# Macaron FFN–mixer–FFN kernel: placement of the next pass's head steps in the looped schedule, build-time order assertions, and placement of the GpSimd spread-table build

A Trainium2 kernel in raw Bass, reviewed for correctness before it was run.

## The reference

~~~python
import numpy as np
import jax
import jax.numpy as jnp
def _softmax(x, axis=-1):
    return jax.nn.softmax(x, axis=axis)
def _gelu(x):
    return jax.nn.gelu(x, approximate=True)
def _silu(x):
    return jax.nn.silu(x)
def _sigmoid(x):
    return jax.nn.sigmoid(x)
def _layernorm(x, axis=-1, eps=1e-05):
    m = jnp.mean(x, axis=axis, keepdims=True)
    v = jnp.var(x, axis=axis, keepdims=True)
    return (x - m) / jnp.sqrt(v + eps)
def _scatter_add(tgt, idx, src, axis=0):
    return tgt.at[idx].add(src)
def _segment_sum(src, seg, n):
    return jax.ops.segment_sum(src, seg, n)
kernel_name = 'mk_macaron_d1_jaxref_r8_c2c39a'
def setup_inputs(seed: int=0):
    np.random.seed(seed)
    _w = jnp.asarray
    def _L0_attn_setup():
        import jax, jax.numpy as jnp
        import numpy as np
        from jax import lax
        D_MODEL, D_STATE, D_CONV, EXPAND = (128, 16, 4, 2)
        D_INNER = EXPAND * D_MODEL
        DT_RANK = (D_MODEL + 15) // 16
        B, T = (4, 256)
        def _causal_depthwise_conv(xb, conv_w, conv_b):
            inp = xb.transpose(0, 2, 1)
            ker = conv_w[:, None, :]
            dn = lax.conv_dimension_numbers(inp.shape, ker.shape, ('NCH', 'OIH', 'NCH'))
            out = lax.conv_general_dilated(inp, ker, window_strides=(1,), padding=[(D_CONV - 1, 0)], dimension_numbers=dn, feature_group_count=D_INNER)
            return (out + conv_b[None, :, None]).transpose(0, 2, 1)
        key = jax.random.key(seed)
        ks = jax.random.split(key, 10)
        s = lambda fan_in: 1.0 / np.sqrt(fan_in)
        return {'x': jax.random.normal(ks[0], (B, T, D_MODEL), dtype=jnp.float32), 'in_proj_w': jax.random.normal(ks[1], (D_MODEL, 2 * D_INNER), dtype=jnp.float32) * s(D_MODEL), 'conv_w': jax.random.normal(ks[2], (D_INNER, D_CONV), dtype=jnp.float32) * s(D_CONV), 'conv_b': jax.random.normal(ks[3], (D_INNER,), dtype=jnp.float32) * 0.1, 'x_proj_w': jax.random.normal(ks[4], (D_INNER, DT_RANK + 2 * D_STATE), dtype=jnp.float32) * s(D_INNER), 'dt_proj_w': jax.random.normal(ks[5], (DT_RANK, D_INNER), dtype=jnp.float32) * s(DT_RANK), 'dt_proj_b': jax.random.normal(ks[6], (D_INNER,), dtype=jnp.float32) * 0.1, 'A_log': jax.random.normal(ks[7], (D_INNER, D_STATE), dtype=jnp.float32) * 0.5, 'D_param': jnp.ones((D_INNER,), dtype=jnp.float32), 'out_proj_w': jax.random.normal(ks[8], (D_INNER, D_MODEL), dtype=jnp.float32) * s(D_INNER)}
    _L0_attn_in = _L0_attn_setup()
    def _L0_ffn_setup():
        import jax, jax.numpy as jnp
        import numpy as np
        B, S, D, E, K = (2, 256, 128, 8, 2)
        H = 4 * D
        key = jax.random.key(seed)
        ks = jax.random.split(key, 6)
        x = jax.random.normal(ks[0], (B, S, D), dtype=jnp.float32)
        lim_g = np.sqrt(6.0 / (D + E)).astype(np.float32)
        W_gate = jax.random.uniform(ks[1], (D, E), minval=-lim_g, maxval=lim_g, dtype=jnp.float32)
        lim1 = np.sqrt(1.0 / D).astype(np.float32)
        lim2 = np.sqrt(1.0 / H).astype(np.float32)
        W1 = jax.random.uniform(ks[2], (E, D, H), minval=-lim1, maxval=lim1, dtype=jnp.float32)
        b1 = jax.random.uniform(ks[3], (E, H), minval=-lim1, maxval=lim1, dtype=jnp.float32)
        W2 = jax.random.uniform(ks[4], (E, H, D), minval=-lim2, maxval=lim2, dtype=jnp.float32)
        b2 = jax.random.uniform(ks[5], (E, D), minval=-lim2, maxval=lim2, dtype=jnp.float32)
        return {'x': x, 'W_gate': W_gate, 'W1': W1, 'b1': b1, 'W2': W2, 'b2': b2}
    _L0_ffn_in = _L0_ffn_setup()
    _d = {'L0_attn_x': _L0_attn_in['x'], 'L0_attn_in_proj_w': _L0_attn_in['in_proj_w'], 'L0_attn_conv_w': _L0_attn_in['conv_w'], 'L0_attn_conv_b': _L0_attn_in['conv_b'], 'L0_attn_x_proj_w': _L0_attn_in['x_proj_w'], 'L0_attn_dt_proj_w': _L0_attn_in['dt_proj_w'], 'L0_attn_dt_proj_b': _L0_attn_in['dt_proj_b'], 'L0_attn_A_log': _L0_attn_in['A_log'], 'L0_attn_D_param': _L0_attn_in['D_param'], 'L0_attn_out_proj_w': _L0_attn_in['out_proj_w'], 'L0_ffn_W_gate': _L0_ffn_in['W_gate'], 'L0_ffn_W1': _L0_ffn_in['W1'], 'L0_ffn_b1': _L0_ffn_in['b1'], 'L0_ffn_W2': _L0_ffn_in['W2'], 'L0_ffn_b2': _L0_ffn_in['b2']}
    _x0 = _d['L0_attn_x']
    _d['L0_attn_x'] = jax.random.normal(jax.random.fold_in(jax.random.key(seed), 1), (4, 512, 128), dtype=_x0.dtype)
    del _x0
    return _d
def reference(L0_attn_x, L0_attn_in_proj_w, L0_attn_conv_w, L0_attn_conv_b, L0_attn_x_proj_w, L0_attn_dt_proj_w, L0_attn_dt_proj_b, L0_attn_A_log, L0_attn_D_param, L0_attn_out_proj_w, L0_ffn_W_gate, L0_ffn_W1, L0_ffn_b1, L0_ffn_W2, L0_ffn_b2):
    def _L0_attn_ref(x, in_proj_w, conv_w, conv_b, x_proj_w, dt_proj_w, dt_proj_b, A_log, D_param, out_proj_w):
        import jax, jax.numpy as jnp
        import numpy as np
        from jax import lax
        D_MODEL, D_STATE, D_CONV, EXPAND = (128, 16, 4, 2)
        D_INNER = EXPAND * D_MODEL
        DT_RANK = (D_MODEL + 15) // 16
        B, T = (4, 256)
        def _causal_depthwise_conv(xb, conv_w, conv_b):
            inp = xb.transpose(0, 2, 1)
            ker = conv_w[:, None, :]
            dn = lax.conv_dimension_numbers(inp.shape, ker.shape, ('NCH', 'OIH', 'NCH'))
            out = lax.conv_general_dilated(inp, ker, window_strides=(1,), padding=[(D_CONV - 1, 0)], dimension_numbers=dn, feature_group_count=D_INNER)
            return (out + conv_b[None, :, None]).transpose(0, 2, 1)
        xz = x @ in_proj_w
        xb, z = jnp.split(xz, 2, axis=-1)
        xb = jax.nn.silu(_causal_depthwise_conv(xb, conv_w, conv_b))
        proj = xb @ x_proj_w
        dt = jax.nn.softplus(proj[..., :DT_RANK] @ dt_proj_w + dt_proj_b)
        b = proj[..., DT_RANK:DT_RANK + D_STATE]
        c = proj[..., DT_RANK + D_STATE:]
        a = -jnp.exp(A_log)
        def step(state, ts):
            u_t, dt_t, b_t, c_t = ts
            da = jnp.exp(dt_t[:, :, None] * a)
            dbu = dt_t[:, :, None] * b_t[:, None, :] * u_t[:, :, None]
            state = da * state + dbu
            y_t = jnp.einsum('bds,bs->bd', state, c_t)
            return (state, y_t)
        state0 = jnp.zeros((x.shape[0], D_INNER, D_STATE), dtype=x.dtype)
        to_t = lambda v: jnp.swapaxes(v, 0, 1)
        _, ys = lax.scan(step, state0, (to_t(xb), to_t(dt), to_t(b), to_t(c)))
        y = jnp.swapaxes(ys, 0, 1)
        y = (y + D_param * xb) * jax.nn.silu(z)
        return y @ out_proj_w
    def _L0_ffn_ref(x, W_gate, W1, b1, W2, b2):
        import jax, jax.numpy as jnp
        import numpy as np
        B, S, D, E, K = (2, 256, 128, 8, 2)
        H = 4 * D
        gate = jnp.einsum('bsd,de->bse', x, W_gate)
        kth = jax.lax.top_k(gate, K)[0][..., -1:]
        mask = jax.nn.softmax(jnp.where(gate >= kth, gate, -jnp.inf), axis=-1)
        h = jax.nn.relu(jnp.einsum('bsd,edh->bseh', x, W1) + b1)
        y = jnp.einsum('bseh,ehd->bsed', h, W2) + b2
        return (y * mask[..., None]).mean(axis=-2)
    x = L0_attn_x
    x = x + 0.5 * _L0_ffn_ref(_layernorm(x, axis=-1), L0_ffn_W_gate, L0_ffn_W1, L0_ffn_b1, L0_ffn_W2, L0_ffn_b2)
    x = x + _L0_attn_ref(_layernorm(x, axis=-1), L0_attn_in_proj_w, L0_attn_conv_w, L0_attn_conv_b, L0_attn_x_proj_w, L0_attn_dt_proj_w, L0_attn_dt_proj_b, L0_attn_A_log, L0_attn_D_param, L0_attn_out_proj_w)
    x = x + 0.5 * _L0_ffn_ref(_layernorm(x, axis=-1), L0_ffn_W_gate, L0_ffn_W1, L0_ffn_b1, L0_ffn_W2, L0_ffn_b2)
    return x
_drawn_inputs = setup_inputs
def setup_inputs(seed=0):
    import zlib
    import numpy as np
    out = dict(_drawn_inputs(seed))
    spreads = {'L0_attn_D_param': (1.0, 0.2)}
    factors = {'L0_ffn_W_gate': 3.018, 'L0_ffn_W1': 3.243, 'L0_ffn_b1': 26.881, 'L0_ffn_b2': 8.0}
    for name, (base, spread) in spreads.items():
        noise = np.random.default_rng([zlib.crc32(name.encode()), seed]).standard_normal(out[name].shape)
        drawn = base * np.exp(spread * noise) if base else spread * noise
        out[name] = jnp.asarray(drawn.astype(out[name].dtype))
    for name, factor in factors.items():
        out[name] = (out[name] * factor).astype(out[name].dtype)
    return out
~~~

## The kernel before

This version passed the check below.

~~~python
from contextlib import ExitStack
import concourse.bass as bass
from concourse import mybir
def macaron_kernel(nc, x, in_proj_w, conv_w, conv_b, x_proj_w, dt_proj_w, dt_proj_b, A_log, D_param,
                   out_proj_w, W_gate, W1, b1, W2, b2, ident_in, out):
    f32, f32r = mybir.dt.float32, mybir.dt.float32r
    ALU, ACT, AX = mybir.AluOpType, mybir.ActivationFunctionType, mybir.AxisListType
    P = 128
    B, T, D = x.shape
    TT = T // P
    E, _, H = W1.shape
    HT = H // P
    UNITS = E * HT
    DI = conv_w.shape[0]
    NH = DI // P
    TAPS = conv_w.shape[1]
    S = A_log.shape[1]
    R = dt_proj_w.shape[0]
    EPS = 1e-5
    FFN_SCALE = 0.5 / E
    ctx = ExitStack()
    with ctx:
        def sb(name, shape, dt=f32):
            return ctx.enter_context(nc.sbuf_tensor(name, shape, dt))
        def sem(name):
            return ctx.enter_context(nc.semaphore(name))
        ident = sb("ident", [P, P])
        w1_hi = sb("w1_hi", [P, E, H], f32r)
        w1_lo = sb("w1_lo", [P, E, H], f32r)
        w2 = sb("w2", [P, E, HT, D])
        VECS = UNITS + 3 * NH
        vec_rows = sb("vec_rows", [VECS, P])
        vec_cols = sb("vec_cols", [P, VECS])
        b2_sb = sb("b2_sb", [E, D])
        w_gate = sb("w_gate", [P, E])
        in_hi = sb("in_hi", [P, 2 * DI], f32r)
        in_lo = sb("in_lo", [P, 2 * DI], f32r)
        conv_sb = sb("conv_sb", [P, NH, TAPS])
        conv_half = sb("conv_half", [P, NH, TAPS])
        convb_half = sb("convb_half", [P, NH])
        xproj_sb = sb("xproj_sb", [P, NH, 2 * S + R])
        dtw_sb = sb("dtw_sb", [2 * S + R, DI])
        alog_sb = sb("alog_sb", [P, NH, S])
        aexp_sb = sb("aexp_sb", [P, NH, S])
        a_neg = sb("a_neg", [P, NH, S])
        convb_sb, dtb_sb, dskip_sb = (vec_cols[:, UNITS + i * NH:UNITS + (i + 1) * NH] for i in range(3))
        outp_sb = sb("outp_sb", [P, NH, D])
        outp_half = sb("outp_half", [P, NH, D])
        spread = sb("spread", [4 * S, 2 * S, P], f32r)
        neg_half = sb("neg_half", [P, TT])
        unused = sb("unused", [P, 1])
        xres = sb("xres", [P, B, TT, D])
        f_stat = sb("f_stat", [P, TT, 6])
        f_mv = sb("f_mv", [P, TT, 2])
        f_var = sb("f_var", [P, TT])
        f_rstd = sb("f_rstd", [P, TT])
        f_norm = sb("f_norm", [P, TT, D])
        f_xT = sb("f_xT", [P, T])
        f_xhi = sb("f_xhi", [P, T], f32r)
        f_xlo = sb("f_xlo", [P, T], f32r)
        gate = sb("gate", [P, TT, E])
        top = sb("top", [P, TT, 8])
        gshift = sb("gshift", [P, TT, E])
        gkeep = sb("gkeep", [P, TT, E])
        gexp = sb("gexp", [P, TT, E])
        gsum = sb("gsum", [P, TT])
        grec = sb("grec", [P, TT])
        mask = sb("mask", [P, TT, E])
        maskT = sb("maskT", [E, T])
        mask_bc = sb("mask_bc", [P, E, T])
        NHB = 4
        hid = sb("hid", [P, NHB, T])
        y_part = sb("y_part", [P, 2, T])
        y_sum = sb("y_sum", [P, T])
        m_stat = sb("m_stat", [P, TT, 6])
        m_mv = sb("m_mv", [P, TT, 2])
        m_var = sb("m_var", [P, TT])
        m_rstd = sb("m_rstd", [P, TT])
        m_xhi = sb("m_xhi", [P, T], f32r)
        m_xlo = sb("m_xlo", [P, T], f32r)
        xpad = sb("xpad", [P, NH, TAPS - 1 + T])
        zg = sb("zg", [P, 2, NH, T])
        u = sb("u", [P, 2, NH, T])
        conv = sb("conv", [P, NH, T])
        conv_th = sb("conv_th", [P, NH, T])
        bc = sb("bc", [4 * S, T], f32r)
        dt_low = sb("dt_low", [2 * S + R, T])
        dt = sb("dt", [P, NH, T])
        dtu = sb("dtu", [P, NH, T])
        decay = sb("decay", [P, 2, NH, T])
        inject = sb("inject", [P, 2, NH, T])
        state = sb("state", [P, 2, NH, T])
        read = sb("read", [P, 2, NH, T])
        y_ssm = sb("y_ssm", [P, NH, T])
        z_th, dt_lin, dt_abs = conv_th, conv, conv_th
        w1_stage = [buf[:, i, :, :].rearrange("p h t -> p (h t)")[:, j * H:(j + 1) * H]
                    for buf in (decay, inject) for i in range(2) for j in range(NH * T // H)]
        in_stage = state[:, 0, 0, 0:2 * DI]
        m_norm = conv[:, :, :].rearrange("p h (q d) -> p (h q) d", d=D)
        mask_dram = nc.dram_tensor("mask_dram", (3, E, T), f32).ap()
        def pb(name):
            return ctx.enter_context(nc.psum_tensor(name, [P, T], f32))
        z_ps = [pb("z_ps0"), pb("z_ps1")]
        ye_ps = [pb("ye_ps0"), pb("ye_ps1")]
        fs_ps = pb("fs_ps")
        ms_ps = pb("ms_ps")
        b_ps = pb("b_ps")
        c_ps = pb("c_ps")
        ld_x = [sem(f"ld_x{b}") for b in range(B)]
        ld_w1 = [sem(f"ld_w1_{e}") for e in range(E)]
        ld_w2 = [sem(f"ld_w2_{i}") for i in range(4)]
        ld_small = sem("ld_small")
        ld_mix = sem("ld_mix")
        w1_hi_done = sem("w1_hi_done")
        w1_lo_done = sem("w1_lo_done")
        vec_turned = sem("vec_turned")
        vec_ready = sem("vec_ready")
        const_set = sem("const_set")
        spread_set = sem("spread_set")
        mix_prep = sem("mix_prep")
        mix_exp = sem("mix_exp")
        mix_split = sem("mix_split")
        x_written = sem("x_written")
        f_ln, f_pow = sem("f_ln"), sem("f_pow")
        f_turned, f_copied, f_hi, f_lo = sem("f_turned"), sem("f_copied"), sem("f_hi"), sem("f_lo")
        f_gated, f_route, f_exp = sem("f_gated"), sem("f_route"), sem("f_exp")
        f_bias = sem("f_bias")
        f_mturned, f_mcopied = sem("f_mturned"), sem("f_mcopied")
        mask_out, mask_in = sem("mask_out"), [sem(f"mask_in{c}") for c in range(E // 2)]
        f_up, f_relu, f_down = sem("f_up"), sem("f_relu"), sem("f_down")
        f_scaled, f_added, f_back = sem("f_scaled"), sem("f_added"), sem("f_back")
        m_ln, m_pow = sem("m_ln"), sem("m_pow")
        m_turned, m_hi, m_lo = sem("m_turned"), sem("m_hi"), sem("m_lo")
        m_inproj, m_evac, m_conv, m_tanh = sem("m_inproj"), sem("m_evac"), sem("m_conv"), sem("m_tanh")
        m_gz, m_u, m_xproj, m_bchi, m_bclo = sem("m_gz"), sem("m_u"), sem("m_xproj"), sem("m_bchi"), sem("m_bclo")
        m_dtproj, m_soft, m_dt, m_dtu = sem("m_dtproj"), sem("m_soft"), sem("m_dt"), sem("m_dtu")
        m_B, m_C, m_decay, m_inject = sem("m_B"), sem("m_C"), sem("m_decay"), sem("m_inject")
        m_scan, m_read, m_sum = sem("m_scan"), sem("m_read"), sem("m_sum")
        m_y, m_outproj = sem("m_y"), sem("m_outproj")
        stored = sem("stored")
        def pass_steps(n, head, last=False):
            steps = []
            for i in range(UNITS):
                steps.append(("F", i, n))
                if n > 0 and i == 2:
                    steps.append(("F", ("scale", E - 1), n - 1))
                if n > 0 and i == 3:
                    steps.append(("F", ("add", E - 1), n - 1))
                if n > 0 and i == 6:
                    steps.append(("F", "epi", n - 1))
                if i % HT == 2 and i > HT:
                    steps.append(("F", ("scale", i // HT - 1), n))
                if i % HT == 3 and i > 2 * HT:
                    steps.append(("F", ("add", i // HT - 1), n))
                steps += [("F", name, n + 1) for name, at in head.items() if at == i]
            steps.append(("F", "tail", n))
            if last:
                steps += [("F", ("scale", E - 1), n), ("F", ("add", E - 1), n), ("F", "epi", n)]
            else:
                steps.append(("F", "split", n + 1))
            return steps
        HEAD = dict(ln=8, turn=12, gate=14, route=15, mask=21, bias=23)
        LATE_HEAD = dict(ln=22, turn=25, gate=27, route=27, mask=31, bias=31)
        FIRST = [("F", s, 0) for s in ("ln", "turn", "split")]
        for st in pass_steps(0, HEAD):
            FIRST.append(st)
            if st[1] == 0:
                FIRST += [("F", "gate", 0), ("F", "route", 0)]
            if st[1] == 2:
                FIRST.append(("F", "mask", 0))
            if st[1] == 3:
                FIRST.append(("F", "bias", 0))
        LOOP_F = [st for n in (1, 2, 3) for st in pass_steps(n, HEAD if n < 3 else LATE_HEAD)]
        LAST = pass_steps(1, {}, last=True)
        M_PLAN = [(None, 7), ("ln", 0, 3), ("turn", 0, 2)]
        M_PLAN += [(("inproj", j), 0, 1) for j in range(2 * NH)] + [("conv", 0, 4), ("xproj", 0, 1),
                                                                    ("dtproj", 0, 2), ("soft", 0, 2)]
        EARLY = {S - 6: ["ln"], S - 5: ["turn"], S - 4: [("inproj", 0)], S - 3: [("inproj", 1)],
                 S - 2: [("inproj", 2)], S - 1: [("inproj", 3), "conv"]}
        for st in range(S):
            M_PLAN += [(st, 0, 1.5)] + [(name, 1, 0) for name in EARLY.get(st, [])]
        M_PLAN += [("xproj", 1, 1), ("gather", 0, 1), ("dtproj", 1, 1), ("epi", 0, 1), ("soft", 1, 2)]
        M_PLAN += [(st, 1, 1.7) for st in range(S)] + [("gather", 1, 1), ("epi", 1, 0)]
        def weave():
            steps, at, units = [], 0, 0
            for name, *place in M_PLAN:
                if name is not None:
                    steps.append(("M", name, place[0]))
                units += place[-1]
                while at < len(LOOP_F) and not (isinstance(LOOP_F[at][1], int)
                                                and UNITS * (LOOP_F[at][2] - 1) + LOOP_F[at][1] >= int(units)):
                    steps.append(LOOP_F[at])
                    at += 1
            return steps + LOOP_F[at:]
        LOOP = weave()
        LOOP_PASSES = 3
        WRITES = ("bias", "epi")
        def written(steps, upto=None):
            return sum(st[1] in WRITES for st in steps[:upto])
        def run(step_f, step_m, fori):
            for i, (_, st, n) in enumerate(FIRST):
                step_f(st, n, n, n % 3, written(FIRST, i))
            with fori(0, 2) as k:
                for i, (kind, st, n) in enumerate(LOOP):
                    w = None
                    if st in WRITES or st == "ln":
                        w = k * written(LOOP) + (written(FIRST) + written(LOOP, i))
                    if kind == "F":
                        b = k * -1 + n if 1 <= n <= 3 else k * 3
                        step_f(st, k * LOOP_PASSES + n, b, n % 3, w)
                    else:
                        step_m(st, k * 2 + n, n, w)
            for i, (_, st, n) in enumerate(LAST):
                step_f(st, 2 * B - 2 + n, B - 2 + n, n % 3, written(FIRST) + 2 * written(LOOP) + written(LAST, i))
        def at_start(g):
            return isinstance(g, int) and g == 0
        block = ctx.enter_context(nc.Block())
        @block.sync
        def _(sp):
            xv = x.rearrange("b (t p) d -> b p t d", p=P)
            ov = out.rearrange("b (t p) d -> b p t d", p=P)
            sp.dma_start(xres[:, 0, :, :], xv[0]).then_inc(ld_x[0], 16)
            sp.dma_start(ident[:, :], ident_in).then_inc(ld_small, 16)
            sp.dma_start(w_gate[:, :], W_gate).then_inc(ld_small, 16)
            sp.dma_start(vec_rows[0:UNITS, :], b1.rearrange("e (h p) -> (e h) p", p=P)).then_inc(ld_small, 16)
            for i, v in enumerate((conv_b, dt_proj_b, D_param)):
                sp.dma_start(vec_rows[UNITS + i * NH:UNITS + (i + 1) * NH, :],
                             v.rearrange("(h p) -> h p", p=P)).then_inc(ld_small, 16)
            sp.dma_start(b2_sb[:, :], b2).then_inc(ld_small, 16)
            for e in range(E):
                sp.dma_start(w1_stage[e], W1[e]).then_inc(ld_w1[e], 16)
                if e % 2 == 1:
                    sp.dma_start(w2[:, e - 1:e + 1, :, :],
                                 W2[e - 1:e + 1].rearrange("e (h p) d -> p e h d", p=P)).then_inc(ld_w2[e // 2], 16)
            for b in range(1, B):
                sp.dma_start(xres[:, b, :, :], xv[b]).then_inc(ld_x[b], 16)
            sp.dma_start(in_stage, in_proj_w).then_inc(ld_mix, 16)
            sp.dma_start(conv_sb[:, :, :], conv_w.rearrange("(h p) k -> p h k", p=P)).then_inc(ld_mix, 16)
            xpv = x_proj_w.rearrange("(h p) r -> p h r", p=P)
            sp.dma_start(xproj_sb[:, :, 0:2 * S], xpv[:, :, R:R + 2 * S]).then_inc(ld_mix, 16)
            sp.dma_start(xproj_sb[:, :, 2 * S:], xpv[:, :, 0:R]).then_inc(ld_mix, 16)
            sp.dma_start(dtw_sb[2 * S:, :], dt_proj_w).then_inc(ld_mix, 16)
            sp.dma_start(alog_sb[:, :, :], A_log.rearrange("(h p) s -> p h s", p=P)).then_inc(ld_mix, 16)
            sp.dma_start(outp_sb[:, :, :], out_proj_w.rearrange("(h p) d -> p h d", p=P)).then_inc(ld_mix, 16)
            def step_f(st, g, b, r, w):
                if st != "mask":
                    return
                sp.wait_ge(f_mcopied, g + 1)
                sp.dma_start(mask_dram[r], maskT[:, :]).then_inc(mask_out, 16)
                for c in range(E // 2):
                    if c == 0:
                        sp.wait_ge(mask_out, 16 * g + 16)
                    elif not at_start(g):
                        sp.wait_ge(f_scaled, E * g - (E - 2 * c - 2))
                    sp.dma_start(mask_bc[:, 2 * c:2 * c + 2, :].rearrange("p e t -> p (e t)"),
                                 mask_dram[r, 2 * c:2 * c + 2, :].rearrange("e t -> (e t)").partition_broadcast(P))\
                        .then_inc(mask_in[c], 16)
            run(step_f, lambda *_: None, sp.Fori)
            for b in range(B):
                total = written(FIRST) + 2 * written(LOOP) + written(LAST)
                sp.wait_ge(x_written, total if b == B - 1 else total - 1)
                sp.dma_start(ov[b], xres[:, b, :, :]).then_inc(stored, 16)
            sp.wait_ge(stored, 16 * B)
        @block.gpsimd
        def _(pool):
            nc.gpsimd.memset(neg_half[:, :], -0.5).then_inc(const_set, 1)
            nc.gpsimd.memset(xpad[:, :, 0:TAPS - 1], 0.0).then_inc(const_set, 1)
            pool.wait_ge(ld_small, 112)
            pool.wait_ge(const_set, 2)
            for r in (0, 2 * S):
                if r:
                    pool.wait_ge(spread_set, 1)
                src = ident[r:r + 2 * S, r:r + 2 * S].unsqueeze(2).to_broadcast([2 * S, 2 * S, P])
                nc.gpsimd.tensor_copy(spread[r:r + 2 * S, :, :], src).then_inc(spread_set, 1)
            pool.wait_ge(spread_set, 2)
            def step_f(st, g, b, r, w):
                if st == "ln":
                    pool.wait_ge(f_ln, 4 * g + 3)
                    nc.gpsimd.tensor_tensor(f_rstd[:, :], f_var[:, :], neg_half[:, :], ALU.pow).then_inc(f_pow, 1)
                if isinstance(st, tuple) and st[0] == "add":
                    add(g, st[1])
            def add(g, e):
                pool.wait_ge(f_scaled, E * g + e + 1)
                if e >= 2:
                    pool.wait_ge(f_added, (E - 1) * g + e - 1)
                nc.gpsimd.tensor_tensor(y_sum[:, :], y_sum[:, :], y_part[:, e % 2, :], ALU.add).then_inc(f_added, 1)
            def step_m(st, m, h2, w):
                if st == "ln":
                    pool.wait_ge(m_ln, 4 * m + 3)
                    nc.gpsimd.tensor_tensor(m_rstd[:, :], m_var[:, :], neg_half[:, :], ALU.pow).then_inc(m_pow, 1)
                if isinstance(st, int) and st >= 1:
                    pool.wait_ge(m_read, S * m + st + 1)
                    if st >= 2:
                        pool.wait_ge(m_sum, (S - 1) * m + st - 1)
                    nc.gpsimd.tensor_tensor(y_ssm[:, :, :], y_ssm[:, :, :], read[:, st % 2, :, :], ALU.add)\
                        .then_inc(m_sum, 1)
            run(step_f, step_m, pool.Fori)
        @block.scalar
        def _(act):
            act.wait_ge(vec_turned, 1)
            nc.scalar.copy(vec_cols[:, :], fs_ps[:, 0:VECS]).then_inc(vec_ready, 1)
            def w1_high(e):
                act.wait_ge(ld_w1[e], 16)
                nc.scalar.copy(w1_hi[:, e, :], w1_stage[e]).then_inc(w1_hi_done, 1)
            def mixer_weights():
                act.wait_ge(ld_mix, 112)
                nc.scalar.copy(in_hi[:, :], in_stage).then_inc(mix_exp, 1)
                nc.scalar.activation(aexp_sb[:, :, :], alog_sb[:, :, :], ACT.Exp).then_inc(mix_exp, 1)
            def step_f(st, g, b, r, w):
                if st == "turn":
                    act.wait_ge(f_turned, g + 1)
                    nc.scalar.copy(f_xT[:, :], fs_ps[:, :]).then_inc(f_copied, 1)
                if st == "split":
                    act.wait_ge(f_copied, g + 1)
                    nc.scalar.copy(f_xhi[:, :], f_xT[:, :]).then_inc(f_hi, 1)
                    if at_start(g):
                        w1_high(0)
                        w1_high(1)
                if st == "route":
                    act.wait_ge(f_route, 8 * g + 3)
                    nc.scalar.activation(gexp[:, :, :], gshift[:, :, :], ACT.Exp).then_inc(f_exp, 1)
                if st == "mask":
                    act.wait_ge(f_mturned, g + 1)
                    nc.scalar.copy(maskT[:, :], fs_ps[0:E, :]).then_inc(f_mcopied, 1)
                if isinstance(st, int):
                    if at_start(g) and st % HT == 0 and st // HT + 2 < E:
                        w1_high(st // HT + 2)
                    if at_start(g) and st == 5 * HT + 2:
                        mixer_weights()
                    act.wait_ge(f_up, UNITS * g + st + 1)
                    if not (at_start(g) and st < NHB):
                        act.wait_ge(f_down, UNITS * g + st - NHB + 1)
                    nc.scalar.activation(hid[:, st % NHB, :], z_ps[st % 2][:, :], ACT.Relu,
                                         bias=vec_cols[:, st:st + 1]).then_inc(f_relu, 1)
            def decays(m, s):
                if s == 0:
                    act.wait_ge(m_dt, m + 1)
                if not (isinstance(m, int) and m == 0 and s < 2):
                    if s >= 2:
                        act.wait_ge(m_scan, NH * (S * m + s - 1))
                for h in range(NH):
                    nc.scalar.activation(decay[:, s % 2, h, :], dt[:, h, :], ACT.Exp,
                                         scale=a_neg[:, h, s:s + 1]).then_inc(m_decay, 1)
            def step_m(st, m, h2, w):
                if st == "turn":
                    act.wait_ge(m_turned, m + 1)
                    nc.scalar.copy(m_xhi[:, :], ms_ps[:, :]).then_inc(m_hi, 1)
                if isinstance(st, tuple) and st[0] == "inproj":
                    j = st[1]
                    act.wait_ge(m_inproj, 2 * NH * m + j + 1)
                    if j < NH:
                        nc.scalar.copy(xpad[:, j, TAPS - 1:], ms_ps[:, :]).then_inc(m_evac, 1)
                    else:
                        nc.scalar.copy(zg[:, h2, j - NH, :], ms_ps[:, :])
                        nc.scalar.activation(z_th[:, j - NH, :], ms_ps[:, :], ACT.Tanh, scale=0.5).then_inc(m_evac, 1)
                if st == "conv":
                    act.wait_ge(m_conv, NH * TAPS * m + NH * TAPS)
                    act.wait_ge(m_gz, m + 1)
                    nc.scalar.activation(conv_th[:, :, :], conv[:, :, :], ACT.Tanh).then_inc(m_tanh, 1)
                if st == "xproj":
                    act.wait_ge(m_xproj, m + 1)
                    nc.scalar.copy(bc[0:2 * S, :], ms_ps[0:2 * S, :]).then_inc(m_bchi, 1)
                    nc.scalar.copy(dt_low[2 * S:, :], ms_ps[2 * S:2 * S + R, :]).then_inc(m_bchi, 1)
                if st == "dtproj":
                    for h in range(NH):
                        ps = (b_ps, c_ps)[h]
                        act.wait_ge(m_dtproj, NH * m + h + 1)
                        nc.scalar.activation(dt_lin[:, h, :], ps[:, :], ACT.Identity, bias=dtb_sb[:, h:h + 1])
                        nc.scalar.activation(dt_abs[:, h, :], ps[:, :], ACT.Abs, bias=dtb_sb[:, h:h + 1])\
                            .then_inc(m_soft, 1)
                    act.wait_ge(m_soft, 4 * m + 2)
                    nc.scalar.activation(dt_abs[:, :, :], dt_abs[:, :, :], ACT.Exp, scale=-1.0).then_inc(m_soft, 1)
                    act.wait_ge(m_soft, 4 * m + 3)
                    nc.scalar.activation(dt_abs[:, :, :], dt_abs[:, :, :], ACT.Ln, bias=1.0).then_inc(m_soft, 1)
                if st == "soft":
                    decays(m, 0)
                if isinstance(st, int) and st + 1 < S:
                    decays(m, st + 1)
            run(step_f, step_m, act.Fori)
        @block.tensor
        def _(pe):
            pe.wait_ge(ld_small, 112)
            nc.tensor.transpose(fs_ps[:, 0:VECS], vec_rows[:, :], ident[0:VECS, 0:VECS]).then_inc(vec_turned, 1)
            pe.wait_ge(vec_ready, 1)
            def down(g, i):
                e, ht = i // HT, i % HT
                pe.wait_ge(f_relu, UNITS * g + i + 1)
                if ht == 0 and not (at_start(g) and e < 2):
                    pe.wait_ge(f_scaled, E * g + e - 1)
                if at_start(g) and ht == 0 and e % 2 == 0:
                    pe.wait_ge(ld_w2[e // 2], 16)
                nc.tensor.matmul(ye_ps[e % 2][:, :], w2[:, e, ht, :], hid[:, i % NHB, :],
                                 start=(ht == 0), stop=(ht == HT - 1)).then_inc(f_down, 1)
            def step_f(st, g, b, r, w):
                if st == "turn":
                    pe.wait_ge(f_ln, 4 * g + 4)
                    for t in range(TT):
                        mm = nc.tensor.transpose(fs_ps[:, t * P:(t + 1) * P], f_norm[:, t, :], ident[:, :])
                    mm.then_inc(f_turned, 1)
                if st == "gate":
                    pe.wait_ge(f_copied, g + 1)
                    for t in range(TT):
                        mm = nc.tensor.matmul(fs_ps[:, t * E:(t + 1) * E], f_xT[:, t * P:(t + 1) * P], w_gate[:, :],
                                              start=True, stop=True)
                    mm.then_inc(f_gated, 1)
                if st == "mask":
                    pe.wait_ge(f_route, 8 * g + 8)
                    for t in range(TT):
                        mm = nc.tensor.transpose(fs_ps[0:E, t * P:(t + 1) * P], mask[:, t, :], ident[:, :])
                    mm.then_inc(f_mturned, 1)
                if isinstance(st, int):
                    e = st // HT
                    if st == 0:
                        pe.wait_ge(f_lo, g + 1)
                    if at_start(g) and st % HT == 0:
                        pe.wait_ge(w1_lo_done, e + 1)
                    if not (at_start(g) and st < 2):
                        pe.wait_ge(f_relu, UNITS * g + st - 1)
                    cols = slice((st % HT) * P, (st % HT + 1) * P)
                    for i, (w, v) in enumerate(((w1_hi, f_xhi), (w1_hi, f_xlo), (w1_lo, f_xhi))):
                        mm = nc.tensor.matmul(z_ps[st % 2][:, :], w[:, e, cols], v[:, :], start=(i == 0), stop=(i == 2))
                    mm.then_inc(f_up, 1)
                    if st >= 2:
                        down(g, st - 2)
                if st == "tail":
                    down(g, UNITS - 2)
                    down(g, UNITS - 1)
                if st == "epi":
                    pe.wait_ge(f_added, (E - 1) * g + E - 1)
                    for t in range(TT):
                        cols = slice(t * P, (t + 1) * P)
                        mm = nc.tensor.transpose(fs_ps[:, cols], y_sum[:, cols], ident[:, :])
                    mm.then_inc(f_back, 1)
                if st == "bias":
                    pe.wait_ge(f_mcopied, g + 1)
                    for t in range(TT):
                        cols = slice(t * P, (t + 1) * P)
                        mm = nc.tensor.matmul(fs_ps[:, cols], maskT[:, cols], b2_sb[:, :], start=True, stop=True)
                    mm.then_inc(f_bias, 1)
            def spread_row(ps, j):
                return nc.tensor.matmul(ps[:, :], spread[:, j, :], bc[:, :], start=True, stop=True)
            def step_m(st, m, h2, w):
                if st == "turn":
                    pe.wait_ge(m_ln, 4 * m + 4)
                    for t in range(TT):
                        mm = nc.tensor.transpose(ms_ps[:, t * P:(t + 1) * P], m_norm[:, t, :], ident[:, :])
                    mm.then_inc(m_turned, 1)
                if isinstance(st, tuple) and st[0] == "inproj":
                    j = st[1]
                    if j == 0:
                        pe.wait_ge(m_lo, m + 1)
                        pe.wait_ge(mix_split, 1)
                    else:
                        pe.wait_ge(m_evac, 2 * NH * m + j)
                    cols = slice(j * P, (j + 1) * P)
                    for i, (w_, v) in enumerate(((in_hi, m_xhi), (in_hi, m_xlo), (in_lo, m_xhi))):
                        mm = nc.tensor.matmul(ms_ps[:, :], w_[:, cols], v[:, :], start=(i == 0), stop=(i == 2))
                    mm.then_inc(m_inproj, 1)
                if st == "xproj":
                    pe.wait_ge(m_u, m + 1)
                    pe.wait_ge(m_evac, 2 * NH * m + 4)
                    for h in range(NH):
                        mm = nc.tensor.matmul(ms_ps[0:2 * S + R, :], xproj_sb[:, h, :], u[:, h2, h, :],
                                              start=(h == 0), stop=(h == NH - 1))
                    mm.then_inc(m_xproj, 1)
                if st == "dtproj":
                    pe.wait_ge(m_bchi, 2 * m + 2)
                    for h in range(NH):
                        ps = (b_ps, c_ps)[h]
                        nc.tensor.matmul(ps[:, :], dtw_sb[2 * S:, h * P:(h + 1) * P], dt_low[2 * S:, :],
                                         start=True, stop=True).then_inc(m_dtproj, 1)
                if st == "soft":
                    pe.wait_ge(m_bclo, m + 1)
                    pe.wait_ge(m_soft, 4 * m + 2)
                    pe.wait_ge(spread_set, 2)
                    spread_row(b_ps, 0).then_inc(m_B, 1)
                if isinstance(st, int):
                    if st >= 1:
                        pe.wait_ge(m_read, S * m + st)
                    spread_row(c_ps, S + st).then_inc(m_C, 1)
                    if st + 1 < S:
                        pe.wait_ge(m_inject, S * m + st + 1)
                        spread_row(b_ps, st + 1).then_inc(m_B, 1)
                if st == "epi":
                    pe.wait_ge(m_y, 3 * m + 3)
                    for t in range(TT):
                        cols = slice(t * P, (t + 1) * P)
                        for h in range(NH):
                            mm = nc.tensor.matmul(ms_ps[:, cols], y_ssm[:, h, cols], outp_half[:, h, :],
                                                  start=(h == 0), stop=(h == NH - 1))
                    mm.then_inc(m_outproj, 1)
            run(step_f, step_m, pe.Fori)
        @block.vector
        def _(dve):
            def w1_low(e):
                dve.wait_ge(w1_hi_done, e + 1)
                nc.vector.tensor_tensor(w1_lo[:, e, :], w1_stage[e], w1_hi[:, e, :].bitcast(f32), ALU.subtract)\
                    .then_inc(w1_lo_done, 1)
            def mixer_weights():
                dve.wait_ge(mix_exp, 2)
                nc.vector.tensor_tensor(in_lo[:, :], in_stage, in_hi[:, :].bitcast(f32), ALU.subtract).then_inc(mix_split, 1)
                nc.vector.tensor_scalar(a_neg[:, :, :], aexp_sb[:, :, :], -1.0, None, ALU.mult).then_inc(mix_prep, 1)
                nc.vector.tensor_scalar(conv_half[:, :, :], conv_sb[:, :, :], 0.5, None, ALU.mult).then_inc(mix_prep, 1)
                nc.vector.tensor_scalar(convb_half[:, :], convb_sb[:, :], 0.5, None, ALU.mult).then_inc(mix_prep, 1)
                nc.vector.tensor_scalar(outp_half[:, :, :], outp_sb[:, :, :], 0.5, None, ALU.mult).then_inc(mix_prep, 1)
                dve.wait_ge(mix_prep, 4)
            def layer_norm(src, stat, mv, var, rstd, norm, ln, power, n):
                nc.vector.memset(unused[:, :], 0.0)
                for t in range(TT):
                    ins = nc.vector.bn_stats(stat[:, t, :], src(t))
                ins.then_inc(ln, 1)
                dve.wait_ge(ln, 4 * n + 1)
                nc.vector.memset(unused[:, :], 0.0)
                for t in range(TT):
                    ins = nc.vector.bn_aggr(mv[:, t, :], stat[:, t, :])
                ins.then_inc(ln, 1)
                dve.wait_ge(ln, 4 * n + 2)
                nc.vector.tensor_scalar(var[:, :], mv[:, :, 1], EPS, None, ALU.add).then_inc(ln, 1)
                dve.wait_ge(power, n + 1)
                for t in range(TT):
                    ins = nc.vector.tensor_scalar(norm[:, t, :], src(t), mv[:, t, 0:1], rstd[:, t:t + 1],
                                                  ALU.subtract, ALU.mult)
                ins.then_inc(ln, 1)
            def per_token(v, j):
                return v[:, :, j:j + 1].to_broadcast([P, TT, E])
            def scale(g, e):
                dve.wait_ge(f_down, UNITS * g + HT * (e + 1))
                if e % 2 == 0:
                    dve.wait_ge(mask_in[e // 2], 16 * g + 16)
                if e >= 3:
                    dve.wait_ge(f_added, (E - 1) * g + e - 2)
                dst = y_sum[:, :] if e == 0 else y_part[:, e % 2, :]
                nc.vector.tensor_tensor(dst, ye_ps[e % 2][:, :], mask_bc[:, e, :], ALU.mult).then_inc(f_scaled, 1)
            def step_f(st, g, b, r, w):
                if st == "ln":
                    if isinstance(g, int) and g < B:
                        dve.wait_ge(ld_x[g], 16)
                        if g == 1:
                            for later in ld_x[2:]:
                                dve.wait_ge(later, 16)
                    if not at_start(g):
                        dve.wait_ge(x_written, w)
                    layer_norm(lambda t: xres[:, b, t, :], f_stat, f_mv, f_var, f_rstd, f_norm, f_ln, f_pow, g)
                if st == "split":
                    dve.wait_ge(f_hi, g + 1)
                    nc.vector.tensor_tensor(f_xlo[:, :], f_xT[:, :], f_xhi[:, :].bitcast(f32), ALU.subtract)\
                        .then_inc(f_lo, 1)
                    if at_start(g):
                        w1_low(0)
                        w1_low(1)
                if st == "route":
                    q = 8 * g
                    dve.wait_ge(f_gated, g + 1)
                    nc.vector.tensor_copy(gate[:, :, :], fs_ps[:, 0:TT * E].rearrange("p (t e) -> p t e", e=E))\
                        .then_inc(f_route, 1)
                    dve.wait_ge(f_route, q + 1)
                    nc.vector.memset(unused[:, :], 0.0)
                    for t in range(TT):
                        ins = nc.vector.max(top[:, t, :], gate[:, t, :])
                    ins.then_inc(f_route, 1)
                    dve.wait_ge(f_route, q + 2)
                    nc.vector.tensor_tensor(gshift[:, :, :], gate[:, :, :], per_token(top, 0), ALU.subtract).then_inc(f_route, 1)
                    nc.vector.tensor_tensor(gkeep[:, :, :], gate[:, :, :], per_token(top, 1), ALU.is_ge).then_inc(f_route, 1)
                    dve.wait_ge(f_route, q + 4)
                    dve.wait_ge(f_exp, g + 1)
                    nc.vector.tensor_tensor(gexp[:, :, :], gexp[:, :, :], gkeep[:, :, :], ALU.mult).then_inc(f_route, 1)
                    dve.wait_ge(f_route, q + 5)
                    nc.vector.tensor_reduce(gsum[:, :], gexp[:, :, :], AX.X, ALU.add).then_inc(f_route, 1)
                    dve.wait_ge(f_route, q + 6)
                    nc.vector.reciprocal(grec[:, :], gsum[:, :]).then_inc(f_route, 1)
                    dve.wait_ge(f_route, q + 7)
                    nc.vector.scalar_tensor_tensor(out=mask[:, :, :], in0=gexp[:, :, :], scalar=FFN_SCALE,
                                                   in1=grec[:, :].unsqueeze(2).to_broadcast([P, TT, E]),
                                                   op0=ALU.mult, op1=ALU.mult).then_inc(f_route, 1)
                if at_start(g) and isinstance(st, int) and st % HT == 0 and st // HT + 2 < E:
                    w1_low(st // HT + 2)
                if at_start(g) and st == 5 * HT + 2:
                    mixer_weights()
                if isinstance(st, tuple) and st[0] == "scale":
                    scale(g, st[1])
                if st == "bias":
                    dve.wait_ge(f_bias, g + 1)
                    if not at_start(g):
                        dve.wait_ge(x_written, w)
                    xb = xres[:, b, :, :].rearrange("p t d -> p (t d)")
                    nc.vector.tensor_tensor(xb, fs_ps[:, :], xb, ALU.add).then_inc(x_written, 1)
                if st == "epi":
                    dve.wait_ge(f_back, g + 1)
                    dve.wait_ge(x_written, w)
                    xb = xres[:, b, :, :].rearrange("p t d -> p (t d)")
                    nc.vector.tensor_tensor(xb, fs_ps[:, :], xb, ALU.add).then_inc(x_written, 1)
            def halves(ps):
                return ps[:, :].unsqueeze(1).to_broadcast([P, NH, T])
            def inject_step(m, s):
                dve.wait_ge(m_B, S * m + s + 1)
                nc.vector.tensor_tensor(inject[:, s % 2, :, :], dtu[:, :, :], halves(b_ps), ALU.mult).then_inc(m_inject, 1)
            def step_m(st, m, h2, w):
                if st == "ln":
                    dve.wait_ge(x_written, w)
                    layer_norm(lambda t: xres[:, m, t, :], m_stat, m_mv, m_var, m_rstd, m_norm, m_ln, m_pow, m)
                if st == "turn":
                    dve.wait_ge(m_hi, m + 1)
                    nc.vector.tensor_tensor(m_xlo[:, :], ms_ps[:, :], m_xhi[:, :].bitcast(f32), ALU.subtract)\
                        .then_inc(m_lo, 1)
                if st == "conv":
                    dve.wait_ge(m_evac, 2 * NH * m + NH)
                    dve.wait_ge(const_set, 2)
                    for k in range(TAPS):
                        for h in range(NH):
                            n = NH * k + h
                            if k == 0:
                                ins = nc.vector.tensor_scalar(conv[:, h, :], xpad[:, h, 0:T], conv_half[:, h, 0:1],
                                                              convb_half[:, h:h + 1], ALU.mult, ALU.add)
                            else:
                                dve.wait_ge(m_conv, NH * TAPS * m + n - 1)
                                ins = nc.vector.scalar_tensor_tensor(
                                    out=conv[:, h, :], in0=xpad[:, h, k:k + T], scalar=conv_half[:, h, k:k + 1],
                                    in1=conv[:, h, :], op0=ALU.mult, op1=ALU.add)
                            ins.then_inc(m_conv, 1)
                    dve.wait_ge(m_evac, 2 * NH * m + 2 * NH)
                    nc.vector.scalar_tensor_tensor(out=zg[:, h2], in0=z_th[:, :, :], scalar=1.0, in1=zg[:, h2],
                                                   op0=ALU.add, op1=ALU.mult).then_inc(m_gz, 1)
                    dve.wait_ge(m_tanh, m + 1)
                    nc.vector.scalar_tensor_tensor(out=u[:, h2], in0=conv_th[:, :, :], scalar=1.0, in1=conv[:, :, :],
                                                   op0=ALU.add, op1=ALU.mult).then_inc(m_u, 1)
                if st == "xproj":
                    dve.wait_ge(m_bchi, 2 * m + 1)
                    nc.vector.tensor_tensor(bc[2 * S:4 * S, :], ms_ps[0:2 * S, :], bc[0:2 * S, :].bitcast(f32), ALU.subtract)\
                        .then_inc(m_bclo, 1)
                if st == "soft":
                    dve.wait_ge(m_soft, 4 * m + 4)
                    nc.vector.scalar_tensor_tensor(out=dt[:, :, :], in0=dt_lin[:, :, :], scalar=0.0, in1=dt_abs[:, :, :],
                                                   op0=ALU.max, op1=ALU.add).then_inc(m_dt, 1)
                    dve.wait_ge(m_dt, m + 1)
                    dve.wait_ge(m_u, m + 1)
                    nc.vector.tensor_tensor(dtu[:, :, :], dt[:, :, :], u[:, h2], ALU.mult).then_inc(m_dtu, 1)
                    dve.wait_ge(m_dtu, m + 1)
                    inject_step(m, 0)
                if isinstance(st, int):
                    n = S * m + st
                    dve.wait_ge(m_inject, n + 1)
                    for h in range(NH):
                        dve.wait_ge(m_decay, NH * n + h + 1)
                        nc.vector.tensor_tensor_scan(state[:, st % 2, h, :], decay[:, st % 2, h, :],
                                                     inject[:, st % 2, h, :], 0.0, ALU.mult, ALU.add).then_inc(m_scan, 1)
                    if st + 1 < S:
                        inject_step(m, st + 1)
                    dve.wait_ge(m_scan, NH * n + NH)
                    dve.wait_ge(m_C, n + 1)
                    if st >= 3:
                        dve.wait_ge(m_sum, (S - 1) * m + st - 2)
                    dst = y_ssm[:, :, :] if st == 0 else read[:, st % 2, :, :]
                    nc.vector.tensor_tensor(dst, state[:, st % 2, :, :], halves(c_ps), ALU.mult).then_inc(m_read, 1)
                if st == "gather":
                    dve.wait_ge(m_sum, (S - 1) * m + S - 1)
                    for h in range(NH):
                        ins = nc.vector.scalar_tensor_tensor(out=y_ssm[:, h, :], in0=u[:, h2, h, :], scalar=dskip_sb[:, h:h + 1],
                                                             in1=y_ssm[:, h, :], op0=ALU.mult, op1=ALU.add)
                        ins.then_inc(m_y, 1)
                    dve.wait_ge(m_y, 3 * m + 2)
                    dve.wait_ge(m_gz, m + 1)
                    nc.vector.tensor_tensor(y_ssm[:, :, :], y_ssm[:, :, :], zg[:, h2], ALU.mult).then_inc(m_y, 1)
                if st == "epi":
                    dve.wait_ge(m_outproj, m + 1)
                    dve.wait_ge(x_written, w)
                    xb = xres[:, m, :, :].rearrange("p t d -> p (t d)")
                    nc.vector.tensor_tensor(xb, ms_ps[:, :], xb, ALU.add).then_inc(x_written, 1)
            run(step_f, step_m, dve.Fori)
_INS = ["L0_attn_x", "L0_attn_in_proj_w", "L0_attn_conv_w", "L0_attn_conv_b", "L0_attn_x_proj_w",
        "L0_attn_dt_proj_w", "L0_attn_dt_proj_b", "L0_attn_A_log", "L0_attn_D_param", "L0_attn_out_proj_w",
        "L0_ffn_W_gate", "L0_ffn_W1", "L0_ffn_b1", "L0_ffn_W2", "L0_ffn_b2"]
def kernel(**inputs):
    import numpy as _np
    import concourse.bacc as _bacc
    from concourse import mybir as _mybir
    from concourse.bass_utils import run_bass_kernel_spmd as _run
    nc = _bacc.Bacc("TRN2", target_bir_lowering=False, num_devices=1)
    arrays, args = {}, []
    for name in _INS:
        a = _np.ascontiguousarray(inputs[name])
        arrays[f"in_{name}_dram"] = a
        args.append(nc.dram_tensor(f"in_{name}_dram", a.shape, _mybir.dt.from_np(a.dtype), kind="ExternalInput").ap())
    ident = _np.eye(128, dtype=_np.float32)
    arrays["in_ident_dram"] = ident
    args.append(nc.dram_tensor("in_ident_dram", ident.shape, _mybir.dt.float32, kind="ExternalInput").ap())
    shape = tuple(inputs["L0_attn_x"].shape)
    args.append(nc.dram_tensor("out_0_dram", shape, _mybir.dt.float32, kind="ExternalOutput").ap())
    macaron_kernel(nc, *args)
    r = _run(nc, [arrays], core_ids=[0])
    return r.results[0]["out_0_dram"]
~~~

## The change

The kernel weaves eight FFN passes with four mixer passes. This change moves the head (layer norm, turn, gate, route, mask, bias) of loop pass 2 to the late slots, where pass 3's already was, so that the second FFN of a batch normalises a residual that already holds the mixer's output. Four `behind` assertions state this order and check it while the schedule is built. The GpSimd copies that fill `spread` move from the kernel's start into FFN pass 0 at unit 4, so that the first layer norm's `pow` need not wait for them.

~~~diff
--- before.py
+++ after.py
@@ -159,9 +159,9 @@
             else:
                 steps.append(("F", "split", n + 1))
             return steps
         HEAD = dict(ln=8, turn=12, gate=14, route=15, mask=21, bias=23)
-        LATE_HEAD = dict(ln=22, turn=25, gate=27, route=27, mask=31, bias=31)
+        LATE_HEAD = dict(ln=23, turn=26, gate=27, route=28, mask=30, bias=31)
         FIRST = [("F", s, 0) for s in ("ln", "turn", "split")]
         for st in pass_steps(0, HEAD):
             FIRST.append(st)
             if st[1] == 0:
@@ -169,9 +169,9 @@
             if st[1] == 2:
                 FIRST.append(("F", "mask", 0))
             if st[1] == 3:
                 FIRST.append(("F", "bias", 0))
-        LOOP_F = [st for n in (1, 2, 3) for st in pass_steps(n, HEAD if n < 3 else LATE_HEAD)]
+        LOOP_F = [st for n in (1, 2, 3) for st in pass_steps(n, HEAD if n < 2 else LATE_HEAD)]
         LAST = pass_steps(1, {}, last=True)
         M_PLAN = [(None, 7), ("ln", 0, 3), ("turn", 0, 2)]
         M_PLAN += [(("inproj", j), 0, 1) for j in range(2 * NH)] + [("conv", 0, 4), ("xproj", 0, 1),
                                                                     ("dtproj", 0, 2), ("soft", 0, 2)]
@@ -192,8 +192,14 @@
                     steps.append(LOOP_F[at])
                     at += 1
             return steps + LOOP_F[at:]
         LOOP = weave()
+        def behind(later, earlier):
+            assert LOOP.index(later) > LOOP.index(earlier), (later, earlier)
+        behind(("M", "ln", 0), ("F", "epi", 0))
+        behind(("M", "ln", 1), ("F", "epi", 1))
+        behind(("F", "ln", 3), ("M", "epi", 0))
+        behind(("F", "ln", 4), ("M", "epi", 1))
         LOOP_PASSES = 3
         WRITES = ("bias", "epi")
         def written(steps, upto=None):
             return sum(st[1] in WRITES for st in steps[:upto])
@@ -264,20 +270,23 @@
         @block.gpsimd
         def _(pool):
             nc.gpsimd.memset(neg_half[:, :], -0.5).then_inc(const_set, 1)
             nc.gpsimd.memset(xpad[:, :, 0:TAPS - 1], 0.0).then_inc(const_set, 1)
-            pool.wait_ge(ld_small, 112)
             pool.wait_ge(const_set, 2)
-            for r in (0, 2 * S):
-                if r:
-                    pool.wait_ge(spread_set, 1)
-                src = ident[r:r + 2 * S, r:r + 2 * S].unsqueeze(2).to_broadcast([2 * S, 2 * S, P])
-                nc.gpsimd.tensor_copy(spread[r:r + 2 * S, :, :], src).then_inc(spread_set, 1)
-            pool.wait_ge(spread_set, 2)
+            def make_spread():
+                pool.wait_ge(ld_small, 112)
+                for r in (0, 2 * S):
+                    if r:
+                        pool.wait_ge(spread_set, 1)
+                    src = ident[r:r + 2 * S, r:r + 2 * S].unsqueeze(2).to_broadcast([2 * S, 2 * S, P])
+                    nc.gpsimd.tensor_copy(spread[r:r + 2 * S, :, :], src).then_inc(spread_set, 1)
+                pool.wait_ge(spread_set, 2)
             def step_f(st, g, b, r, w):
                 if st == "ln":
                     pool.wait_ge(f_ln, 4 * g + 3)
                     nc.gpsimd.tensor_tensor(f_rstd[:, :], f_var[:, :], neg_half[:, :], ALU.pow).then_inc(f_pow, 1)
+                if at_start(g) and st == HT:
+                    make_spread()
                 if isinstance(st, tuple) and st[0] == "add":
                     add(g, st[1])
             def add(g, e):
                 pool.wait_ge(f_scaled, E * g + e + 1)
~~~

## The check

The check is the build for the chip, then a run in the instruction-level simulator with its race detector on. The run must end, and the outputs must be finite and agree with the reference within bounds. The ways it can end:

A. it passes
B. a data race: two accesses to the same memory (SBUF, PSUM or DRAM) that nothing orders, a PSUM bank conflict among them
C. a semaphore race: a wait that different increments can meet, or an increment or clear that is not ordered with a wait and can change what the wait sees
D. deadlock or hang: instructions wait on each other for ever, whether the build finds the cycle, the simulator stops, or the run times out
E. NaN or inf turns up in an output or on the way
F. wrong values: finite, but they differ from the reference by more than the check allows
G. a read of memory that was never written or still holds another tile's data, or an access out of bounds
H. the build refuses the kernel: no space, an operand or instruction that the hardware rules do not allow, or a check of the builder such as low-precision accumulation
I. the chip stops the program with an error

## The review, before the run

Sizes: B=4, T=512, TT=4, E=8, HT=4, UNITS=32, S=16, NH=2. Every engine walks the same list, `FIRST`, `LOOP` twice, `LAST`. The risk is therefore a wait met only by a later step, or a buffer whose ordering came from the old positions.

**Order assertions.** `M_PLAN` adds 7+3+2+4+4+1+2+2 = 25 units before state 0.
- State 10 brings the sum to 41.5, and M `ln` 1 follows. F `epi` 1 stands after unit 32+6 = 38, so the order holds.
- F `epi` 0 follows unit 6, and `(None, 7)` emits it before M `ln` 0.
- The 16 states reach 49. M `epi` 0 is appended at 52, while F `ln` 3 now follows unit 32+23 = 55.
- M `epi` 1 is appended at about 83.2, while F `ln` 4 follows unit 64+23 = 87.

All four assertions hold, and every tuple given to `LOOP.index` exists.

**Residual values.** In trip 1, `ln` 3 is g=6 with `b = k * -1 + n` = 2, and M `epi` 0 is m=2. The old head put that `ln` after unit 40, ahead of the mixer's write to the same batch. The new order is the one the reference needs. For g=4, g=5 and g=7 the mixer's epilogue also precedes `ln`.

**`x_written`.** Only DVE increments it: 2 in `FIRST`, 8 per trip and 2 in `LAST`, 20 in all. `w` is recomputed from list positions, so it follows the move. The SP store waits are 19 and 20.

**`fs_ps`.** It is shared by turn, gate, mask, bias and epi.
- Turn (26) waits for `f_ln`. DVE's `ln` (23) stands after DVE's `epi` (6) and waits for `x_written`.
- Gate waits for `f_copied`, mask for `f_route, 8 * g + 8`, and bias for `f_mcopied`.
- Bias at 31 is read by DVE, and the next PE writer is `epi` at unit 6 of the next pass. That waits for `f_added`, which depends on `scale` 7, issued on DVE at unit 2, after the bias. This chain already served pass 3, where bias was also at 31.

**Mask path.**
- `maskT` is rewritten only after route of the next pass. That stands on DVE after `scale` 0, which waited for `mask_in[0]`, so the earlier output DMA has ended.
- SP's waits at c=1, 2, 3 are 8g−4, 8g−2 and 8g. The last is met by `scale` 7 at unit 2 of the next pass and blocks SP alone.
- `scale(g, 0)` at unit 6 needs only `mask_in[0]`, issued before those waits. There is no cycle.
- `mask_dram[r]` still rotates 2, 0, 1 in each trip.

**`f_xT`, `f_xhi`, `f_xlo`.** Turn still precedes split, and split follows tail. ACT has passed the last `f_up` before it overwrites `f_xhi`. PE's unit 0 waited for `f_lo` before a later turn allows `f_xT` to change. These are safe.

**Head deadlock.** DVE route waits for `f_gated` (27) and `f_exp` (ACT, the same step). ACT waits for `f_route, 8 * g + 3`, produced before DVE blocks. Pool's `add` 4 at unit 23 needs `scale` 4 at 22. The order inside the mixer is unchanged.

**`make_spread`.** The condition `at_start(g) and st == HT` is true once. In the loop g is not an int, and in `LAST` it is 6 or 7. `ident` is covered by `pool.wait_ge(ld_small, 112)`, seven DMAs of 16. PE reads `spread` only after `pe.wait_ge(spread_set, 2)`. `neg_half` and `xpad` keep the `const_set` wait at the top. PE, the other user of the small loads, has its own `ld_small` wait, so nothing leaned on Pool's early one.

**Shapes, space, numerics.** No tile, operand, bank or dtype changes.

**Least trust.** The late head of pass 2, where bias at 31 is followed closely by tail, split and the next pass's `fs_ps` epilogue. The DVE, Pool and PE chain through `f_scaled` and `f_added` closes it.

A 94%, B 2%, C 1%, D 1%, E 0.3%, F 1%, G 0.3%, H 0.3%, I 0.1%.
Forecast: A.

## The result

The version passed the check.

## Which parts matter

Each of these was run through the same check:

- the change without its part at lines 163 to 163 (from `LATE_HEAD = dict(ln=22, turn=25, gate=27, route=27, mask=31, bias=31)`) of the kernel before: passed the check
- the change without its part at lines 173 to 173 (from `LOOP_F = [st for n in (1, 2, 3) for st in pass_steps(n, HEAD if n < 3 `) of the kernel before: was refused by the build ("AssertionError: (('F', 'ln', 3), ('M', 'epi', 0)) /   line 697, in kernel: macaron_kernel(nc, *args) /   line 200, in macaron_kernel: behind(("F", "ln", 3), ("M", "epi", 0))")

## Why

**The late heads and the assertions.** Of the two parts run separately, the new `LOOP_F` line is the one the build cannot do without while the assertions stand. `M_PLAN` adds 25 units before the mixer's states and 24 for the first half's states. `xproj`, `gather` and `dtproj` add one each, so `("M", "epi", 0)` is appended at unit count 52, when F units up to 51 are out.

With `HEAD if n < 2 else LATE_HEAD`, `("F", "ln", 3)` follows unit 32+23 = 55, which is after it. With the old `n < 3`, that `ln` follows unit 32+8 = 40, which is before it. The run without the new `LOOP_F` line shows this: the build stops at `behind(("F", "ln", 3), ("M", "epi", 0))`.

**What the order protects.** In trip k=1, F step n=3 is g=6 with `b = k * -1 + n` = 2, and M epilogue 0 is m=2. DVE runs both in list order. The wait `dve.wait_ge(x_written, w)` counts only writes listed earlier, so it cannot hold the layer norm back for a write listed later. No semaphore restores the order if the list is wrong.

By the code, the kernel before therefore normalised batch 2 for its second FFN without the mixer's output, and it still passed. The value check did not catch that order. The build refusal comes from the new assertion, and no run shown measures the size of the error.

**The exact late slots.** The run that keeps the old `LATE_HEAD` passed, so 23/26/27/28/30/31 against 22/25/27/27/31/31 is a choice of schedule. For pass 2 the assertion needs `ln` at 20 or later: 19 gives unit 51, emitted before the epilogue (not run). For pass 3 the epilogue is appended at count 83 and `ln` 4 follows unit 64+23 = 87.

**PSUM buffer `fs_ps`.** A bias at unit 31 leaves the buffer in use at the end of a pass. Its next PE writer is `epi` at unit 6 of the following pass, which waits for `pe.wait_ge(f_added, (E - 1) * g + E - 1)`. The last of those adds needs `scale` 7, which DVE issues at unit 2, after its own read of the bias. By unit 6 PE has also waited for `scale` 7 through `f_scaled` in `down`, whose `E * g + e - 1` with e=1 counts every scale of the pass before. Without the `f_added` wait the bias would therefore still be safe, but the transpose could read `y_sum` before Pool's last add (not run).

**The Pool chain at unit 23.** Within one unit, `add` 4 is listed before `ln`. Pool's `add` 4 waits for `f_scaled`, which DVE raises in `scale` 4 at unit 22. DVE's wait for the `pow` of this `ln`, `dve.wait_ge(power, n + 1)`, comes later, and the wait on `f_added` in `scale` 4 is for `add` 2, listed at unit 15. The producers of `f_scaled` and `f_added` stand earlier in the list, and the `pow`, in the same `ln` step, waits for `f_ln` increments that DVE makes before its own wait, so no cycle forms.

**The moved `spread` build.** `if at_start(g) and st == HT` is true once, in `FIRST`, so `spread_set` stops at 2. `make_spread` keeps its own `pool.wait_ge(ld_small, 112)`, seven loads of 16. PE reads the table only after `pe.wait_ge(spread_set, 2)`, in a mixer step of the loop. Without `at_start`, the copies would be repeated in later passes, with no wait of their own to order them against PE's reads (not run). This part was not run on its own.

**Not settled.** No run shown gives the check's bounds, the output error before and after, or any time saved.

## On a chip

The pass says nothing about speed, and no time is shown for either version. The Trainium skill's page "ScalarE: Activation LUTs" puts a switch between table sets at about 2.7 µs, so moving the route step's `Exp` among the mixer's `Tanh`, `Exp` and `Ln` calls may change how many switches a chip pays. Numerical agreement on a chip rests on nothing shown.

## The review in hindsight

The forecast was right. The deciding step was counting the weave in units: "M `epi` 0 is appended at 52, while F `ln` 3 now follows unit 32+23 = 55." The run without the new `LOOP_F` line stopped at exactly that pair, which agrees with the count; the run confirms the order, not each number. Tracing `fs_ps` through `f_added` and `scale` 7 closed the other place that the move made tighter.

One thing was left undrawn. The review says the old head "put that `ln` after unit 40, ahead of the mixer's write to the same batch" and that the new order is the one the reference needs. It does not add that the version with the old order had passed. The check's value bounds therefore let that order through, and the assertion is what guards it. This does not change the letter, but it weakens any reading of a pass as proof of the data flow.

## What to carry to other kernels

When a schedule is woven from a list and waits are computed from list positions, a wait can only cover writes listed earlier. Check each reader against each writer of the same buffer in the list itself, with real counts for every trip. A pass within tolerance need not prove that order: here the version with `ln` 3 ahead of the mixer's epilogue passed, and the same order was refused once an assertion at build time stated it. When setup work moves later in an engine's stream, check that it runs exactly once and that every reader is still ordered behind it, as PE is here by its own wait.
